# A change to a kernel

A Trainium2 kernel in raw Bass. Each change is traced through the code before it is run; then its result is given, and at the end why.

## The inputs

From the reference program:

~~~python
kernel_name = 'mk_cond_resid_d2_seqx_r8_15dd5c'
~~~

The reference program's inputs, by name, type and shape:

~~~text
x: float32 [128, 32, 512]
itok_B_0_2: int32 [128]
itok_B_78_3631: int32 [128]
L0_cond_W: float32 [512, 512]
L0_cond_lora_A: float32 [5, 512, 32]
L0_cond_lora_B_w: float32 [512, 32]
L1_cond_log_dt: float32 [32]
L1_cond_C: float32 [32, 64, 2]
L1_cond_log_A_real: float32 [32, 64]
L1_cond_A_imag: float32 [32, 64]
L1_cond_D: float32 [32]
~~~

## The kernel

This version passes the check below.

~~~python
from contextlib import ExitStack
import math
import concourse.bass as bass
from concourse import mybir
F32 = mybir.dt.float32
F32R = mybir.dt.float32r
I32 = mybir.dt.int32
ALU = mybir.AluOpType
ACT = mybir.ActivationFunctionType
AX = mybir.AxisListType
P = 128
H = 32
L = 512
CH = L // P
NLAB = 5
RANK = 32
LOW = NLAB * RANK
LORA_SCALING = 0.5
NST = 64
LB = 32
LA = L // LB
HG = P // LA
NG = H // HG
PADK = P + L
TR = 4
FIRST = 2
HALF = L // 2
WA = L + LOW
XG = 4
ACT_KGEN_HEAD = 12
DVE_KGEN_HEAD = 16
PE_KGEN_HEAD = 22
T_HEAD = H - TR
ROUND = 1.5 * 2.0 ** 23
LN2_HI = 0.693145751953125
LN2_LO = 1.42860682030941723e-6
def conditioned_residual(nc, x, lab, length, wa, lora_bt, log_dt, ssm, d_skip, out):
    ctx = ExitStack()
    with ctx:
        def sb(name, shape, dt=F32):
            return ctx.enter_context(nc.sbuf_tensor(name, shape, dt))
        def ps(name, shape):
            return ctx.enter_context(nc.psum_tensor(name, shape, F32))
        def sem(name):
            return ctx.enter_context(nc.semaphore(name))
        x_all = sb("x_all", [P, H, L])
        x_slot = sb("x_slot", [P, TR, L])
        xt_hi = sb("xt_hi", [P, 2, CH, P], F32R)
        xt_lo = sb("xt_lo", [P, 2, CH, P], F32R)
        w_raw = sb("w_raw", [P, CH, WA])
        w_hi = sb("w_hi", [P, CH, WA], F32R)
        w_lo = sb("w_lo", [P, CH, WA], F32R)
        b_raw = sb("b_raw", [3 * RANK, L])
        b_stack = sb("b_stack", [3 * RANK, L], F32R)
        low_stack = sb("low_stack", [3 * RANK, 2, P], F32R)
        waited = sb("waited", [1, TR])
        low_prod = sb("low_prod", [P, LOW])
        low_sel = sb("low_sel", [P, 2, RANK])
        ident = sb("ident", [P, P])
        lab_i = sb("lab_i", [P, 1], I32)
        len_i = sb("len_i", [P, 1], I32)
        lab_f = sb("lab_f", [P, 1])
        lab_neg = sb("lab_neg", [P, 1])
        len_f = sb("len_f", [P, 1])
        lab_iota = sb("lab_iota", [P, NLAB, RANK])
        lab_mask = sb("lab_mask", [P, NLAB, RANK])
        l_iota = sb("l_iota", [P, L])
        len_mask = sb("len_mask", [P, L], I32)
        logs = sb("logs", [P, 2, H])
        prm = sb("prm", [P, 3, H])
        d_row = sb("d_row", [1, H])
        ex = sb("ex", [P, 2, H])
        e_k = sb("e_k", [P, 2, H])
        e_r = sb("e_r", [P, 2, H])
        e_p = sb("e_p", [P, 2, H])
        e_i = sb("e_i", [P, 2, H], I32)
        half_a = sb("half_a", [P, H])
        re_dta = sb("re_dta", [P, H])
        turns = sb("turns", [P, H])
        tmp = sb("tmp", [P, 12, H])
        recip = sb("recip", [P, H])
        ramp_b = sb("ramp_b", [P, LB])
        ramp_a = sb("ramp_a", [P, LA])
        shift = sb("shift", [P, 2])
        sign = sb("sign", [P, 1])
        NQ, NP = H * LB, H * LA
        phase = sb("phase", [P, NQ + 2 * NP + 2 * H])
        whole = sb("whole", [P, NQ + 2 * NP + 2 * H])
        mag = sb("mag", [P, NQ + NP])
        k_d = sb("k_d", [1, H, LA])
        k_one = sb("k_one", [1, HG, LB])
        k_sb = sb("k_sb", [P, NG, HG * LB])
        zeros = sb("zeros", [H, P])
        t_raw = sb("t_raw", [P, TR, L])
        t_hi = sb("t_hi", [P, TR, L], F32R)
        t_lo = sb("t_lo", [P, TR, L], F32R)
        k_pad = nc.dram_tensor("k_pad", (H, PADK), F32).ap()
        xt_ps = [ps(f"xt_ps{i}", [P, CH, P]) for i in range(2)]
        y_ps = [ps(f"y_ps{i}", [P, 2, L]) for i in range(2)]
        y1 = [y[:, :, 0:HALF] for y in y_ps]
        low_ps = [y[:, 1, HALF:HALF + LOW] for y in y_ps]
        y2 = [y_ps[i % 2][:, i // 2, :] for i in range(4)]
        lowt_ps = ps("lowt_ps", [P, L])
        k_ps = ps("k_ps", [P, NG // 2, HG * LB])
        x_load = [sem(f"x_load{i}") for i in range(2)]
        x_here = sem("x_here")
        slot_load = [sem(f"slot_load{i}") for i in range(2)]
        w_load = [sem(f"w_load{c}") for c in range(CH)]
        b_load = sem("b_load")
        idx_load = sem("idx_load")
        prm_load = sem("prm_load")
        t_load = [sem(f"t_load{i}") for i in range(TR)]
        k_stored = sem("k_stored")
        zeros_stored = sem("zeros_stored")
        out_stored = [sem(f"out_stored{i}") for i in range(TR)]
        consts = sem("consts")
        ident_zero = sem("ident_zero")
        w_split = sem("w_split")
        b_split = sem("b_split")
        hi_done = sem("hi_done")
        dve_own = sem("dve_own")
        masks = sem("masks")
        slot_full = sem("slot_full")
        xt_done = sem("xt_done")
        xt_hi_done = sem("xt_hi_done")
        xt_lo_done = sem("xt_lo_done")
        low_done = sem("low_done")
        low_read = sem("low_read")
        sel_done = sem("sel_done")
        lowt_done = sem("lowt_done")
        lowst_hi = sem("lowst_hi")
        lowst_done = sem("lowst_done")
        y_done = sem("y_done")
        y_read = sem("y_read")
        pool_own = sem("pool_own")
        k_args = sem("k_args")
        k_funcs = sem("k_funcs")
        k_den = sem("k_den")
        k_recip = sem("k_recip")
        k_factors = sem("k_factors")
        k_product = sem("k_product")
        k_out = sem("k_out")
        t_hi_done = sem("t_hi_done")
        t_lo_done = sem("t_lo_done")
        block = ctx.enter_context(nc.Block())
        def f32(ap):
            return ap.bitcast(F32)
        @block.sync
        def _(sp):
            def load_x(n):
                sp.dma_start(x_all[:, XG * n:XG * n + XG, :],
                             x[:, XG * n:XG * n + XG, :]).then_inc(x_load[n % 2], 16)
            def x_arrived(n):
                sp.wait_ge(x_load[n % 2], 16 * (n // 2 + 1))
                sp.nop().then_inc(x_here, XG)
            def load_slot(h):
                sp.dma_start(x_slot[:, h:h + 1, :], x[:, h:h + 1, :]).then_inc(slot_load[h], 16)
            def load_w(c):
                sp.dma_start(w_raw[:, c, :], wa[c * P:(c + 1) * P, :]).then_inc(w_load[c], 16)
            load_slot(0)
            load_w(0)
            load_w(1)
            load_slot(1)
            load_w(2)
            load_w(3)
            load_x(0)
            load_x(1)
            for n in range(H // XG):
                x_arrived(n)
                if n + 2 < H // XG:
                    load_x(n + 2)
            sp.wait_ge(k_out, 2)
            for j in range(HG):
                rows = k_pad[j:H:HG, 0:L].rearrange("g (a b) -> a g b", b=LB)
                sp.dma_start(rows, k_sb[LA * j:LA * j + LA, :, LB * j:LB * j + LB]).then_inc(k_stored, 16)
            sp.wait_ge(k_stored, 16 * HG)
            sp.wait_ge(zeros_stored, 16)
            def load_t(k, slot):
                window = bass.AP(k_pad.tensor, k * PADK, [[1, P], [1, L]])
                sp.dma_start(t_raw[:, slot, :], window).then_inc(t_load[slot], 16)
            def store(h, slot):
                sp.wait_ge(y_read, h + H + 1)
                sp.dma_start(out[:, bass.ds(h, 1), :], x_slot[:, slot:slot + 1, :]).then_inc(out_stored[slot], 16)
            for k in range(TR):
                load_t(k, k)
            for k in range(TR, 2 * TR):
                sp.wait_ge(t_lo_done, k - TR + 1)
                load_t(k, k % TR)
            for h in range(FIRST):
                store(h, h)
            with sp.Fori(0, (H - FIRST) // TR - 1) as turn:
                for u in range(TR):
                    h = turn * TR + FIRST + u
                    sp.wait_ge(t_lo_done, h + 3)
                    load_t(h + 2 + TR, (FIRST + u + 2) % TR)
                    store(h, (FIRST + u) % TR)
            for h in range(H - 2 - TR, H):
                store(h, h % TR)
            for slot in range(TR):
                sp.wait_ge(out_stored[slot], 16 * (H // TR))
        @block.gpsimd
        def _(pool):
            own = [0]
            def step(ins):
                own[0] += 1
                ins.then_inc(pool_own, 1)
                pool.wait_ge(pool_own, own[0])
            g = nc.gpsimd
            g.memset(ident[:], 0.0).then_inc(ident_zero, 1)
            g.iota(lab_iota[:], pattern=[[1, NLAB], [0, RANK]], base=0, channel_multiplier=0,
                   allow_small_or_imprecise_dtypes=True).then_inc(consts, 1)
            pool.wait_ge(ident_zero, 1)
            g.affine_select(out=ident[:], in_=ident[:], compare_op=ALU.not_equal, fill=1.0, base=0,
                            pattern=[[-1, P]], channel_multiplier=1).then_inc(consts, 1)
            g.iota(l_iota[:], pattern=[[1, L]], base=0, channel_multiplier=0,
                   allow_small_or_imprecise_dtypes=True).then_inc(consts, 1)
            for half in range(2):
                rows = slice(NST * half, NST * half + NST)
                g.dma_start(logs[rows, 1, :], ssm[:, 0, :]).then_inc(prm_load, 16)
                g.dma_start(prm[rows, :, :], ssm[:, 1:4, :]).then_inc(prm_load, 16)
            g.dma_start(logs[:, 0, :], log_dt.rearrange("(o h) -> o h", o=1).broadcast_to([P, H]))\
                .then_inc(prm_load, 16)
            g.dma_start(d_row[:], d_skip.rearrange("(o h) -> o h", o=1)).then_inc(prm_load, 16)
            step(g.memset(zeros[:], 0.0))
            g.dma_start(k_pad[:, L:PADK], zeros[:]).then_inc(zeros_stored, 16)
            step(g.iota(ramp_b[:], pattern=[[-1, LB]], base=LB - 1, channel_multiplier=0,
                        allow_small_or_imprecise_dtypes=True))
            step(g.iota(ramp_a[:], pattern=[[-LB, LA]], base=LB * (LA - 1), channel_multiplier=0,
                        allow_small_or_imprecise_dtypes=True))
            step(g.memset(shift[:], 0.0))
            step(g.memset(shift[0:NST, 0:1], 0.25))
            step(g.memset(shift[NST:P, 1:2], 0.25))
            step(g.memset(sign[0:NST, :], 1.0))
            step(g.memset(sign[NST:P, :], -1.0))
            step(g.memset(k_d[:], 0.0))
            step(g.memset(k_one[:], 0.0))
            step(g.memset(k_one[:, :, LB - 1:LB], 1.0))
            pool.wait_ge(prm_load, 16 * 6)
            def ts(o, i, s1, s2, op0, op1):
                step(g.tensor_scalar(o, i, s1, s2, op0, op1))
            def tt(o, a, b, op):
                step(g.tensor_tensor(o, a, b, op))
            ts(k_d[:, :, LA - 1], d_row[:], 1.0, 1.0, ALU.add, ALU.mult)
            ts(logs[:], logs[:], -87.0, 88.0, ALU.max, ALU.min)
            ts(e_k[:], logs[:], 1.0 / math.log(2.0), ROUND, ALU.mult, ALU.add)
            ts(e_k[:], e_k[:], 1.0, -ROUND, ALU.mult, ALU.add)
            ts(e_p[:], e_k[:], -LN2_HI, 0.0, ALU.mult, ALU.add)
            tt(e_r[:], logs[:], e_p[:], ALU.add)
            ts(e_p[:], e_k[:], -LN2_LO, 0.0, ALU.mult, ALU.add)
            tt(e_r[:], e_r[:], e_p[:], ALU.add)
            ts(e_p[:], e_r[:], 1.0 / math.factorial(7), 1.0 / math.factorial(6), ALU.mult, ALU.add)
            for n in range(5, -1, -1):
                tt(e_p[:], e_p[:], e_r[:], ALU.mult)
                ts(e_p[:], e_p[:], 1.0, 1.0 / math.factorial(n), ALU.mult, ALU.add)
            ts(e_i[:], e_k[:], 127.0, float(2 ** 23), ALU.add, ALU.mult)
            tt(ex[:], e_p[:], e_i[:].bitcast(F32), ALU.mult)
            dt, neg_re = ex[:, 0, :], ex[:, 1, :]
            a_im, c_re, c_im = prm[:, 0, :], prm[:, 1, :], prm[:, 2, :]
            tt(re_dta[:], dt, neg_re, ALU.mult)
            ts(re_dta[:], re_dta[:], -1.0, 0.0, ALU.mult, ALU.add)
            ts(half_a[:], re_dta[:], 0.5, 0.0, ALU.mult, ALU.add)
            tt(turns[:], a_im, dt, ALU.mult)
            ts(turns[:], turns[:], 1.0 / (2.0 * math.pi), 0.0, ALU.mult, ALU.add)
            def outer(o, v, ramp, n):
                tt(o.rearrange("p (h n) -> p h n", n=n), v.unsqueeze(2).to_broadcast([P, H, n]),
                   ramp.unsqueeze(1).to_broadcast([P, H, n]), ALU.mult)
            q_at, u_at, v_at, s_at = 0, NQ, NQ + NP, NQ + 2 * NP
            outer(phase[:, q_at:u_at], turns[:], ramp_b[:], LB)
            outer(phase[:, u_at:v_at], turns[:], ramp_a[:], LA)
            ts(phase[:, v_at:s_at], phase[:, u_at:v_at], shift[:, 1:2], 1.0, ALU.add, ALU.mult)
            ts(phase[:, q_at:v_at], phase[:, q_at:v_at], shift[:, 0:1], 1.0, ALU.add, ALU.mult)
            ts(phase[:, s_at:s_at + H], turns[:], 0.5, 0.0, ALU.mult, ALU.add)
            ts(phase[:, s_at + H:], turns[:], 1.0, 0.0, ALU.mult, ALU.add)
            ts(whole[:], phase[:], 1.0, ROUND, ALU.mult, ALU.add)
            ts(whole[:], whole[:], 1.0, -ROUND, ALU.mult, ALU.add)
            tt(phase[:], phase[:], whole[:], ALU.subtract)
            outer(mag[:, 0:NQ], re_dta[:], ramp_b[:], LB)
            outer(mag[:, NQ:NQ + NP], re_dta[:], ramp_a[:], LA)
            g.nop().then_inc(k_args, 1)
            pool.wait_ge(k_funcs, 3)
            tanh, sin_half, sin_one = half_a[:], phase[:, s_at:s_at + H], phase[:, s_at + H:]
            q = phase[:, q_at:u_at]
            u, v = phase[:, u_at:v_at], phase[:, v_at:s_at]
            T = [tmp[:, i, :] for i in range(12)]
            tt(T[0], neg_re, neg_re, ALU.mult)
            tt(T[1], a_im, a_im, ALU.mult)
            tt(T[0], T[0], T[1], ALU.add)
            ts(T[1], tanh, -1.0, 1.0, ALU.mult, ALU.add)
            own[0] += 1
            g.tensor_tensor(T[2], T[0], T[1], ALU.mult).then_inc(pool_own, 1)
            pool.wait_ge(pool_own, own[0])
            g.nop().then_inc(k_den, 1)
            ts(T[3], tanh, 1.0, 0.0, ALU.add, ALU.add)
            tt(T[4], sin_half, sin_half, ALU.mult)
            tt(T[4], T[4], T[3], ALU.mult)
            tt(T[4], tanh, T[4], ALU.subtract)
            ts(T[4], T[4], 2.0, 0.0, ALU.mult, ALU.add)
            tt(T[5], T[3], sin_one, ALU.mult)
            tt(T[6], T[5], a_im, ALU.mult)
            tt(T[7], T[4], neg_re, ALU.mult)
            tt(T[6], T[6], T[7], ALU.subtract)
            tt(T[7], T[5], neg_re, ALU.mult)
            tt(T[8], T[4], a_im, ALU.mult)
            tt(T[7], T[7], T[8], ALU.add)
            tt(T[8], c_re, T[6], ALU.mult)
            tt(T[9], c_im, T[7], ALU.mult)
            tt(T[9], T[8], T[9], ALU.add)
            tt(T[8], c_re, T[7], ALU.mult)
            tt(T[10], c_im, T[6], ALU.mult)
            tt(T[10], T[8], T[10], ALU.subtract)
            pool.wait_ge(k_recip, 1)
            ts(recip[:], recip[:], 2.0, 0.0, ALU.mult, ALU.add)
            tt(T[9], T[9], recip[:], ALU.mult)
            ts(T[9], T[9], sign[:], 1.0, ALU.mult, ALU.mult)
            tt(T[10], T[10], recip[:], ALU.mult)
            tt(q, q, mag[:, 0:NQ], ALU.mult)
            tt(u, u, mag[:, NQ:NQ + NP], ALU.mult)
            tt(v, v, mag[:, NQ:NQ + NP], ALU.mult)
            def by_head(o, i, c):
                tt(o.rearrange("p (h n) -> p h n", n=LA), i.rearrange("p (h n) -> p h n", n=LA),
                   c.unsqueeze(2).to_broadcast([P, H, LA]), ALU.mult)
            by_head(u, u, T[9])
            by_head(v, v, T[10])
            own[0] += 1
            g.tensor_tensor(u, u, v, ALU.add).then_inc(pool_own, 1)
            pool.wait_ge(pool_own, own[0])
            g.nop().then_inc(k_factors, 1)
            def split_t(k, slot):
                pool.wait_ge(t_hi_done, k + 1)
                g.tensor_tensor(t_lo[:, slot, :], t_raw[:, slot, :], f32(t_hi[:, slot, :]),
                                ALU.subtract).then_inc(t_lo_done, 1)
            with pool.Fori(0, H // TR) as turn:
                for slot in range(TR):
                    split_t(turn * TR + slot, slot)
        @block.scalar
        def _(act):
            s = nc.scalar
            act.dma_start(lab_i[:], lab.rearrange("(p o) -> p o", o=1)).then_inc(idx_load, 16)
            act.dma_start(len_i[:], length.rearrange("(p o) -> p o", o=1)).then_inc(idx_load, 16)
            for r in range(3):
                act.dma_start(b_raw[r * RANK:(r + 1) * RANK, :], lora_bt).then_inc(b_load, 16)
            def fill_slot(slot, head):
                s.copy(x_slot[:, slot, :], x_all[:, head, :] if isinstance(head, int)
                       else x_all[:, bass.ds(head, 1), :]).then_inc(slot_full, 1)
            def split_xt_hi(step, slot):
                act.wait_ge(xt_done, step + 1)
                s.copy(xt_hi[:, slot, :, :], xt_ps[slot][:]).then_inc(xt_hi_done, 1)
            def split_t_hi(k, slot, turn):
                act.wait_ge(t_load[slot], 16 * (turn + 1))
                s.copy(t_hi[:, slot, :], t_raw[:, slot, :]).then_inc(t_hi_done, 1)
            def split_w_hi(c):
                act.wait_ge(w_load[c], 16)
                s.copy(w_hi[:, c, :], w_raw[:, c, :]).then_inc(hi_done, 1)
            split_xt_hi(0, 0)
            split_w_hi(0)
            split_w_hi(1)
            split_w_hi(2)
            split_w_hi(3)
            split_xt_hi(1, 1)
            act.wait_ge(b_load, 48)
            s.mul(b_stack[:], b_raw[:], LORA_SCALING).then_inc(hi_done, 1)
            act.wait_ge(x_here, 3)
            fill_slot(0, 2)
            def pass1(h, p, to_pass2=None):
                act.wait_ge(xt_done, h + 2)
                if to_pass2 is None:
                    act.wait_ge(x_here, h + 4)
                    fill_slot(1 - p, h + 3)
                else:
                    act.wait_ge(y_read, to_pass2 + 1)
                    fill_slot(to_pass2, to_pass2)
                act.wait_ge(lowt_done, h + 1)
                s.copy(low_stack[0:RANK, p, :], lowt_ps[0:RANK, 0:P]).then_inc(lowst_hi, 1)
                s.copy(low_stack[2 * RANK:3 * RANK, p, :], lowt_ps[0:RANK, 0:P]).then_inc(lowst_hi, 1)
                act.wait_ge(y_done, h + 1)
                split_xt_hi(h + 2, p)
            def heads(first, last):
                with act.Fori(first // 2, last // 2) as pair:
                    for u in range(2):
                        pass1(pair * 2 + u, u, None)
            heads(0, ACT_KGEN_HEAD)
            act.wait_ge(k_args, 1)
            s.activation(half_a[:], half_a[:], ACT.Tanh).then_inc(k_funcs, 1)
            s.activation(mag[:], mag[:], ACT.Exp).then_inc(k_funcs, 1)
            heads(ACT_KGEN_HEAD, ACT_KGEN_HEAD + 2)
            s.activation(phase[:], phase[:], ACT.Sin, scale=2.0 * math.pi).then_inc(k_funcs, 1)
            heads(ACT_KGEN_HEAD + 2, PE_KGEN_HEAD)
            for half in range(2):
                act.wait_ge(k_product, half + 1)
                s.copy(k_sb[:, half * NG // 2:(half + 1) * NG // 2, :], k_ps[:]).then_inc(k_out, 1)
                heads(PE_KGEN_HEAD + 2 * half, PE_KGEN_HEAD + 2 * half + 2)
            heads(PE_KGEN_HEAD + 4, T_HEAD)
            for h in range(T_HEAD, H):
                pass1(h, h % 2, None if h + 3 < H else h + 3 - H)
                split_t_hi(h - T_HEAD, h - T_HEAD, 0)
            def pass2(h, u, turn=None):
                if h is not H - 1:
                    act.wait_ge(y_done, h + H)
                    split_xt_hi(h + H + 1, (u + 1) % 2)
                if turn is not None:
                    slot = (u + 2) % TR
                    split_t_hi(h + 2, slot, turn + 1)
                    act.wait_ge(out_stored[slot], (turn + 1) * 16)
                    fill_slot(slot, h + 2)
            pass2(1, 1)
            fill_slot(3, 3)
            with act.Fori(0, (H - FIRST) // TR) as turn:
                for u in range(TR):
                    pass2(turn * TR + FIRST + u, (FIRST + u) % TR, turn)
            pass2(H - 2, (H - 2) % TR)
        @block.tensor
        def _(pe):
            mm = nc.tensor.matmul
            def transposes(step, slot, ring):
                if not (isinstance(step, int) and step < 2):
                    pe.wait_ge(slot_full, step - 1)
                if not (isinstance(step, int) and step < 2):
                    pe.wait_ge(xt_lo_done, step - 1)
                for c in range(CH):
                    last = nc.tensor.transpose(xt_ps[slot][:, c, :], x_slot[:, ring, c * P:(c + 1) * P],
                                               ident[:])
                last.then_inc(xt_done, 1)
            def pass1(h, p):
                first = isinstance(h, int) and h == 0
                pe.wait_ge(xt_hi_done, h + 1)
                pe.wait_ge(xt_lo_done, h + 1)
                if not (isinstance(h, int) and h < 2):
                    pe.wait_ge(y_read, h - 1)
                def products(bank, c, n):
                    o = y_ps[p][:, bank, 0:n]
                    w = slice(bank * HALF, bank * HALF + n)
                    mm(o, xt_hi[:, p, c, :], w_hi[:, c, w], start=(c == 0), stop=False,
                       skip_group_check=True)
                    mm(o, xt_hi[:, p, c, :], w_lo[:, c, w], start=False, stop=False,
                       skip_group_check=True)
                    return mm(o, xt_lo[:, p, c, :], w_hi[:, c, w], start=False, stop=False,
                              skip_group_check=True)
                for c in range(CH):
                    if first:
                        pe.wait_ge(w_split, c + 1)
                    last = products(1, c, WA - HALF)
                last.then_inc(low_done, 1)
                for c in range(CH):
                    if c == CH - 1:
                        pe.wait_ge(sel_done, h + 1)
                        if not first:
                            pe.wait_ge(lowst_done, h)
                        nc.tensor.transpose(lowt_ps[0:RANK, 0:P], low_sel[:, p, :], ident[:])\
                            .then_inc(lowt_done, 1)
                    products(0, c, HALF)
                transposes(h + 2, p, p)
                pe.wait_ge(lowst_done, h + 1)
                if first:
                    pe.wait_ge(b_split, 1)
                for bank in range(2):
                    last = mm(y_ps[p][:, bank, 0:HALF], low_stack[:, p, :],
                              b_stack[:, bank * HALF:(bank + 1) * HALF], start=False, stop=True,
                              skip_group_check=True)
                last.then_inc(y_done, 1)
            def heads(first, last):
                with pe.Fori(first // 2, last // 2) as pair:
                    for u in range(2):
                        pass1(pair * 2 + u, u)
            pe.wait_ge(consts, 3)
            pe.wait_ge(slot_load[0], 16)
            transposes(0, 0, 0)
            pe.wait_ge(slot_load[1], 16)
            transposes(1, 1, 1)
            pass1(0, 0)
            pass1(1, 1)
            heads(2, PE_KGEN_HEAD)
            pe.wait_ge(k_factors, 1)
            for half in range(2):
                if half:
                    pe.wait_ge(k_out, half)
                for g in range(half * NG // 2, (half + 1) * NG // 2):
                    o = k_ps[:, g % (NG // 2), :]
                    pq = phase[:, NQ + g * HG * LA:NQ + (g + 1) * HG * LA]
                    mm(o, pq, phase[:, g * HG * LB:(g + 1) * HG * LB], start=True, stop=False)
                    last = mm(o, k_d[:, g * HG:(g + 1) * HG, :].rearrange("o h a -> o (h a)"),
                              k_one[:].rearrange("o h b -> o (h b)"), start=False, stop=True)
                last.then_inc(k_product, 1)
                heads(PE_KGEN_HEAD + 2 * half, PE_KGEN_HEAD + 2 * half + 2)
            heads(PE_KGEN_HEAD + 4, H - 2)
            pass1(H - 2, 0)
            pass1(H - 1, 1)
            def pass2(h, u, ahead=True):
                p = u % 2
                if ahead:
                    transposes(h + H + 1, 1 - p, (u + 1) % TR)
                pe.wait_ge(xt_hi_done, h + H + 1)
                pe.wait_ge(xt_lo_done, h + H + 1)
                pe.wait_ge(t_hi_done, h + 1)
                pe.wait_ge(t_lo_done, h + 1)
                pe.wait_ge(y_read, h + H - 1 if isinstance(h, int) and h < 2 else h + H - 3)
                for c in range(CH):
                    o, t = y2[u][:, 0:L - c * P], slice(c * P, L)
                    mm(o, xt_hi[:, p, c, :], t_hi[:, u, t], start=(c == 0), stop=False)
                    mm(o, xt_hi[:, p, c, :], t_lo[:, u, t], start=False, stop=False)
                    last = mm(o, xt_lo[:, p, c, :], t_hi[:, u, t], start=False, stop=(c == CH - 1))
                last.then_inc(y_done, 1)
            pass2(0, 0, ahead=False)
            pass2(1, 1)
            with pe.Fori(0, (H - FIRST) // TR) as turn:
                for u in range(TR):
                    pass2(turn * TR + FIRST + u, (FIRST + u) % TR)
            pass2(H - 2, (H - 2) % TR)
            pass2(H - 1, (H - 1) % TR, ahead=False)
        @block.vector
        def _(dve):
            v = nc.vector
            own = [0]
            def step(ins):
                own[0] += 1
                ins.then_inc(dve_own, 1)
                dve.wait_ge(dve_own, own[0])
            def split_xt_lo(st, slot):
                dve.wait_ge(xt_hi_done, st + 1)
                v.tensor_tensor(xt_lo[:, slot, :, :], xt_ps[slot][:], f32(xt_hi[:, slot, :, :]),
                                ALU.subtract).then_inc(xt_lo_done, 1)
            dve.wait_ge(idx_load, 32)
            step(v.tensor_copy(lab_f[:], lab_i[:]))
            step(v.tensor_copy(len_f[:], len_i[:]))
            step(v.tensor_scalar(lab_neg[:], lab_f[:], 0.0, float(NLAB), ALU.is_lt, ALU.mult))
            step(v.tensor_tensor(lab_f[:], lab_f[:], lab_neg[:], ALU.add))
            step(v.tensor_scalar(lab_f[:], lab_f[:], 0.0, float(NLAB - 1), ALU.max, ALU.min))
            dve.wait_ge(consts, 3)
            v.tensor_scalar(lab_mask[:], lab_iota[:], lab_f[:], None, ALU.is_equal).then_inc(masks, 1)
            v.tensor_scalar(len_mask[:], l_iota[:], len_f[:], None, ALU.is_lt).then_inc(masks, 1)
            split_xt_lo(0, 0)
            for c in range(CH):
                dve.wait_ge(hi_done, c + 1)
                v.tensor_tensor(w_lo[:, c, :], w_raw[:, c, :], f32(w_hi[:, c, :]), ALU.subtract)\
                    .then_inc(w_split, 1)
            split_xt_lo(1, 1)
            dve.wait_ge(hi_done, CH + 1)
            lo = slice(2 * RANK, 3 * RANK)
            v.scalar_tensor_tensor(b_stack[lo, :], b_raw[lo, :], LORA_SCALING, f32(b_stack[lo, :]),
                                   ALU.mult, ALU.subtract).then_inc(b_split, 1)
            dve.wait_ge(masks, 1)
            def pass1(h, p):
                dve.wait_ge(low_done, h + 1)
                v.tensor_tensor(low_prod[:], low_ps[p], lab_mask[:].rearrange("p l r -> p (l r)"),
                                ALU.mult).then_inc(low_read, 1)
                dve.wait_ge(low_read, h + 1)
                v.tensor_reduce(low_sel[:, p, :], low_prod[:].rearrange("p (l r) -> p r l", l=NLAB),
                                AX.X, ALU.add).then_inc(sel_done, 1)
                dve.wait_ge(lowst_hi, 2 * h + 2)
                v.tensor_tensor(low_stack[RANK:2 * RANK, p, :], lowt_ps[0:RANK, 0:P],
                                f32(low_stack[0:RANK, p, :]), ALU.subtract).then_inc(lowst_done, 1)
                dve.wait_ge(y_done, h + 1)
                xh = x_all[:, bass.ds(h, 1), :].rearrange("p o (b n) -> p (o b) n", b=2)
                v.tensor_tensor(xh, y1[p], xh, ALU.add).then_inc(y_read, 1)
                split_xt_lo(h + 2, p)
            def heads(first, last):
                with dve.Fori(first // 2, last // 2) as pair:
                    for u in range(2):
                        pass1(pair * 2 + u, u)
            heads(0, DVE_KGEN_HEAD)
            dve.wait_ge(k_den, 1)
            v.reciprocal(recip[:], tmp[:, 2, :]).then_inc(k_recip, 1)
            heads(DVE_KGEN_HEAD, H)
            def pass2(h, u, ahead=True):
                if ahead:
                    split_xt_lo(h + H + 1, (u + 1) % 2)
                dve.wait_ge(y_done, h + H + 1)
                v.memset(waited[:, u:u + 1], 0.0)
                dve.wait_ge(masks, 2)
                v.copy_predicated(x_slot[:, u, :], len_mask[:], y2[u][:, ::-1]).then_inc(y_read, 1)
            pass2(0, 0, ahead=False)
            pass2(1, 1)
            with dve.Fori(0, (H - FIRST) // TR) as turn:
                for u in range(TR):
                    pass2(turn * TR + FIRST + u, (FIRST + u) % TR)
            pass2(H - 2, (H - 2) % TR)
            pass2(H - 1, (H - 1) % TR, ahead=False)
def kernel(x, itok_B_0_2, itok_B_78_3631, L0_cond_W, L0_cond_lora_A, L0_cond_lora_B_w,
           L1_cond_log_dt, L1_cond_C, L1_cond_log_A_real, L1_cond_A_imag, L1_cond_D):
    import numpy as np
    import concourse.bacc as bacc
    from concourse.bass_utils import run_bass_kernel_spmd
    C = np.asarray(L1_cond_C)
    ssm = np.stack([np.asarray(L1_cond_log_A_real).T, np.asarray(L1_cond_A_imag).T,
                    C[:, :, 0].T, C[:, :, 1].T], axis=1)
    arrays = {
        "x": np.asarray(x),
        "lab": np.asarray(itok_B_0_2),
        "length": np.asarray(itok_B_78_3631),
        "wa": np.concatenate([np.asarray(L0_cond_W).T,
                              np.asarray(L0_cond_lora_A).transpose(1, 0, 2).reshape(L, LOW)], axis=1),
        "lora_bt": np.asarray(L0_cond_lora_B_w).T,
        "log_dt": np.asarray(L1_cond_log_dt),
        "ssm": ssm,
        "d_skip": np.asarray(L1_cond_D),
    }
    arrays = {"in_" + k: np.ascontiguousarray(v) for k, v in arrays.items()}
    nc = bacc.Bacc("TRN2", target_bir_lowering=False, num_devices=1)
    args = [nc.dram_tensor(k, v.shape, mybir.dt.from_np(v.dtype), kind="ExternalInput").ap()
            for k, v in arrays.items()]
    out = nc.dram_tensor("out_0", (P, H, L), F32, kind="ExternalOutput").ap()
    conditioned_residual(nc, *args, out)
    r = run_bass_kernel_spmd(nc, [arrays], core_ids=[0])
    return r.results[0]["out_0"]
~~~

## The check

Each version is built for the chip and then run in the instruction-level simulator with its race detector on. The run must end, and the outputs must be finite and agree with the reference within bounds. A version can fail by a data race, a semaphore race, a deadlock, NaN or inf, wrong values, a read of memory that it has not written, or a refusal by the build. The simulator fills memory that was never written with NaN and refuses most reads of bytes that still belong to an earlier tile.

## Change 1, to the kernel above

~~~diff
--- before.py
+++ after.py
@@ -22,15 +22,16 @@
 HG = P // LA
 NG = H // HG
 PADK = P + L
-TR = 4
-FIRST = 2
+TR = 6
+FIRST, TURNS = 4, 4
+LAST = FIRST + TURNS * TR
 HALF = L // 2
 WA = L + LOW
 XG = 4
 ACT_KGEN_HEAD = 12
 DVE_KGEN_HEAD = 16
 PE_KGEN_HEAD = 22
-T_HEAD = H - TR
+T_HEAD = H - 4
 ROUND = 1.5 * 2.0 ** 23
 LN2_HI = 0.693145751953125
 LN2_LO = 1.42860682030941723e-6
@@ -99,7 +100,7 @@
         y_ps = [ps(f"y_ps{i}", [P, 2, L]) for i in range(2)]
         y1 = [y[:, :, 0:HALF] for y in y_ps]
         low_ps = [y[:, 1, HALF:HALF + LOW] for y in y_ps]
-        y2 = [y_ps[i % 2][:, i // 2, :] for i in range(4)]
+        y2 = [y[:, 0, :] for y in y_ps]
         lowt_ps = ps("lowt_ps", [P, L])
         k_ps = ps("k_ps", [P, NG // 2, HG * LB])
         x_load = [sem(f"x_load{i}") for i in range(2)]
@@ -129,6 +130,7 @@
         sel_done = sem("sel_done")
         lowt_done = sem("lowt_done")
         lowst_hi = sem("lowst_hi")
+        lowst_hi2 = sem("lowst_hi2")
         lowst_done = sem("lowst_done")
         y_done = sem("y_done")
         y_read = sem("y_read")
@@ -183,21 +185,21 @@
                 sp.dma_start(out[:, bass.ds(h, 1), :], x_slot[:, slot:slot + 1, :]).then_inc(out_stored[slot], 16)
             for k in range(TR):
                 load_t(k, k)
-            for k in range(TR, 2 * TR):
+            for k in range(TR, FIRST + 4):
                 sp.wait_ge(t_lo_done, k - TR + 1)
                 load_t(k, k % TR)
             for h in range(FIRST):
                 store(h, h)
-            with sp.Fori(0, (H - FIRST) // TR - 1) as turn:
+            with sp.Fori(0, TURNS) as turn:
                 for u in range(TR):
                     h = turn * TR + FIRST + u
-                    sp.wait_ge(t_lo_done, h + 3)
-                    load_t(h + 2 + TR, (FIRST + u + 2) % TR)
+                    sp.wait_ge(t_lo_done, h - 1)
+                    load_t(h + 4, (FIRST + u + 4) % TR)
                     store(h, (FIRST + u) % TR)
-            for h in range(H - 2 - TR, H):
+            for h in range(LAST, H):
                 store(h, h % TR)
             for slot in range(TR):
-                sp.wait_ge(out_stored[slot], 16 * (H // TR))
+                sp.wait_ge(out_stored[slot], 16 * len(range(slot, H, TR)))
         @block.gpsimd
         def _(pool):
             own = [0]
@@ -332,6 +334,8 @@
             with pool.Fori(0, H // TR) as turn:
                 for slot in range(TR):
                     split_t(turn * TR + slot, slot)
+            for k in range(H // TR * TR, H):
+                split_t(k, k % TR)
         @block.scalar
         def _(act):
             s = nc.scalar
@@ -371,7 +375,9 @@
                     fill_slot(to_pass2, to_pass2)
                 act.wait_ge(lowt_done, h + 1)
                 s.copy(low_stack[0:RANK, p, :], lowt_ps[0:RANK, 0:P]).then_inc(lowst_hi, 1)
-                s.copy(low_stack[2 * RANK:3 * RANK, p, :], lowt_ps[0:RANK, 0:P]).then_inc(lowst_hi, 1)
+                act.wait_ge(lowst_hi, h + 1)
+                s.copy(low_stack[2 * RANK:3 * RANK, p, :], f32(low_stack[0:RANK, p, :]))\
+                    .then_inc(lowst_hi2, 1)
                 act.wait_ge(y_done, h + 1)
                 split_xt_hi(h + 2, p)
             def heads(first, last):
@@ -393,21 +399,28 @@
             for h in range(T_HEAD, H):
                 pass1(h, h % 2, None if h + 3 < H else h + 3 - H)
                 split_t_hi(h - T_HEAD, h - T_HEAD, 0)
-            def pass2(h, u, turn=None):
-                if h is not H - 1:
-                    act.wait_ge(y_done, h + H)
-                    split_xt_hi(h + H + 1, (u + 1) % 2)
-                if turn is not None:
-                    slot = (u + 2) % TR
-                    split_t_hi(h + 2, slot, turn + 1)
-                    act.wait_ge(out_stored[slot], (turn + 1) * 16)
-                    fill_slot(slot, h + 2)
+            def pass2(h, u):
+                act.wait_ge(y_done, h + H)
+                split_xt_hi(h + H + 1, (u + 1) % 2)
             pass2(1, 1)
             fill_slot(3, 3)
-            with act.Fori(0, (H - FIRST) // TR) as turn:
+            for h in range(2, FIRST):
+                pass2(h, h)
+                split_t_hi(h + 2, h + 2, 0)
+                fill_slot(h + 2, h + 2)
+            with act.Fori(0, TURNS) as turn:
                 for u in range(TR):
-                    pass2(turn * TR + FIRST + u, (FIRST + u) % TR, turn)
-            pass2(H - 2, (H - 2) % TR)
+                    h = turn * TR + FIRST + u
+                    pass2(h, (FIRST + u) % TR)
+                    split_t_hi(h + 2, u, turn + 1)
+                    act.wait_ge(out_stored[u], (turn + 1) * 16)
+                    fill_slot(u, h + 2)
+            for h in range(LAST, H - 1):
+                pass2(h, h % TR)
+                if h + 2 < H:
+                    split_t_hi(h + 2, (h + 2) % TR, (h + 2) // TR)
+                    act.wait_ge(out_stored[(h + 2) % TR], (h + 2) // TR * 16)
+                    fill_slot((h + 2) % TR, h + 2)
         @block.tensor
         def _(pe):
             mm = nc.tensor.matmul
@@ -440,15 +453,15 @@
                         pe.wait_ge(w_split, c + 1)
                     last = products(1, c, WA - HALF)
                 last.then_inc(low_done, 1)
-                for c in range(CH):
-                    if c == CH - 1:
-                        pe.wait_ge(sel_done, h + 1)
-                        if not first:
-                            pe.wait_ge(lowst_done, h)
-                        nc.tensor.transpose(lowt_ps[0:RANK, 0:P], low_sel[:, p, :], ident[:])\
-                            .then_inc(lowt_done, 1)
+                for c in range(CH - 1):
                     products(0, c, HALF)
+                pe.wait_ge(sel_done, h + 1)
+                if not first:
+                    pe.wait_ge(lowst_done, h)
+                nc.tensor.transpose(lowt_ps[0:RANK, 0:P], low_sel[:, p, :], ident[:]).then_inc(lowt_done, 1)
+                products(0, CH - 1, HALF)
                 transposes(h + 2, p, p)
+                pe.wait_ge(lowst_hi2, h + 1)
                 pe.wait_ge(lowst_done, h + 1)
                 if first:
                     pe.wait_ge(b_split, 1)
@@ -492,20 +505,20 @@
                 pe.wait_ge(xt_lo_done, h + H + 1)
                 pe.wait_ge(t_hi_done, h + 1)
                 pe.wait_ge(t_lo_done, h + 1)
-                pe.wait_ge(y_read, h + H - 1 if isinstance(h, int) and h < 2 else h + H - 3)
+                pe.wait_ge(y_read, h + H - 1)
                 for c in range(CH):
-                    o, t = y2[u][:, 0:L - c * P], slice(c * P, L)
+                    o, t = y2[p][:, 0:L - c * P], slice(c * P, L)
                     mm(o, xt_hi[:, p, c, :], t_hi[:, u, t], start=(c == 0), stop=False)
                     mm(o, xt_hi[:, p, c, :], t_lo[:, u, t], start=False, stop=False)
                     last = mm(o, xt_lo[:, p, c, :], t_hi[:, u, t], start=False, stop=(c == CH - 1))
                 last.then_inc(y_done, 1)
-            pass2(0, 0, ahead=False)
-            pass2(1, 1)
-            with pe.Fori(0, (H - FIRST) // TR) as turn:
+            for h in range(FIRST):
+                pass2(h, h, ahead=h > 0)
+            with pe.Fori(0, TURNS) as turn:
                 for u in range(TR):
                     pass2(turn * TR + FIRST + u, (FIRST + u) % TR)
-            pass2(H - 2, (H - 2) % TR)
-            pass2(H - 1, (H - 1) % TR, ahead=False)
+            for h in range(LAST, H):
+                pass2(h, h % TR, ahead=h < H - 1)
         @block.vector
         def _(dve):
             v = nc.vector
@@ -545,7 +558,7 @@
                 dve.wait_ge(low_read, h + 1)
                 v.tensor_reduce(low_sel[:, p, :], low_prod[:].rearrange("p (l r) -> p r l", l=NLAB),
                                 AX.X, ALU.add).then_inc(sel_done, 1)
-                dve.wait_ge(lowst_hi, 2 * h + 2)
+                dve.wait_ge(lowst_hi, h + 1)
                 v.tensor_tensor(low_stack[RANK:2 * RANK, p, :], lowt_ps[0:RANK, 0:P],
                                 f32(low_stack[0:RANK, p, :]), ALU.subtract).then_inc(lowst_done, 1)
                 dve.wait_ge(y_done, h + 1)
@@ -566,14 +579,14 @@
                 dve.wait_ge(y_done, h + H + 1)
                 v.memset(waited[:, u:u + 1], 0.0)
                 dve.wait_ge(masks, 2)
-                v.copy_predicated(x_slot[:, u, :], len_mask[:], y2[u][:, ::-1]).then_inc(y_read, 1)
-            pass2(0, 0, ahead=False)
-            pass2(1, 1)
-            with dve.Fori(0, (H - FIRST) // TR) as turn:
+                v.copy_predicated(x_slot[:, u, :], len_mask[:], y2[u % 2][:, ::-1]).then_inc(y_read, 1)
+            for h in range(FIRST):
+                pass2(h, h, ahead=h > 0)
+            with dve.Fori(0, TURNS) as turn:
                 for u in range(TR):
                     pass2(turn * TR + FIRST + u, (FIRST + u) % TR)
-            pass2(H - 2, (H - 2) % TR)
-            pass2(H - 1, (H - 1) % TR, ahead=False)
+            for h in range(LAST, H):
+                pass2(h, h % TR, ahead=h < H - 1)
 def kernel(x, itok_B_0_2, itok_B_78_3631, L0_cond_W, L0_cond_lora_A, L0_cond_lora_B_w,
            L1_cond_log_dt, L1_cond_C, L1_cond_log_A_real, L1_cond_A_imag, L1_cond_D):
     import numpy as np
~~~

### Trace

1. Hunks in order.
- Constants: TR 4→6 (x_slot, t_raw, t_hi, t_lo, waited, t_load, out_stored), FIRST=4, TURNS=4, LAST=28, T_HEAD stays 28.
- `y2` becomes bank 0 of each `y_ps`, two entries.
- New semaphore `lowst_hi2`.
- SP: prefetch, loop and tail indices, final waits.
- Pool: tail splits k=30, 31.
- ACT pass1: third block of `low_stack` copied from SBUF, not `lowt_ps`.
- ACT pass2: prologue, loop and tail rewritten.
- PE pass1: the c loop is unrolled around the transpose; a `lowst_hi2` wait is added.
- PE pass2: y_read threshold, `y2[p]`, loop bounds.
- DVE: `lowst_hi` threshold, `y2[u % 2]`, bounds.

2. Space. Bytes per partition: x_all 65536, x_slot 12288, xt pair 8192, three w tensors 32256, the two b tensors 4096, low_stack 1024, low_prod/low_sel/ident/waited 1432, label and length scalars 20, label iota and mask 1280, length iota and mask 4096, logs/prm/d_row 768, exponent set 1280, half_a/re_dta/turns 384, tmp and recip 1664, ramps/shift/sign 204, phase/whole/mag 23040, k_d/k_one/k_sb 7168, zeros 512, three t tensors 36864. The total is 202104. The Trainium skill's SBUF page gives about 208 KiB usable, 212992, so over 10 KB remains. PSUM is unchanged: 2+4+1+1 = 8 banks.

3. ACT low stack. `lowst_hi` now rises once per head, so `act.wait_ge(lowst_hi, h + 1)` is met exactly by the first copy of head h. The second copy then reads completed SBUF bytes, already rounded to F32R, so the copied value is the same. Partitions 0:32 in and 64:96 out are legal starts for ScalarE, and the output keeps dtype F32R.

4. Can ACT and DVE meet in the `lowt_ps` bank? ACT's only read precedes the `lowst_hi` increment, and DVE waits `lowst_hi, h + 1`. The PSUM page's collision rule is therefore kept. The next transpose waits `lowst_done, h` (previous head), which follows DVE's read, which follows ACT's read.

5. Can the PE matmul read the third block too soon? `pe.wait_ge(lowst_hi2, h + 1)` covers 64:96. `lowst_done` covers 32:64 and, through DVE's wait, 0:32. Overwrite at head h+2, same p: ACT has waited `y_done, h + 1`, after the matmul, and that matmul followed DVE's read. Closed.

6. PE pass1 order: products 0..2, waits, transpose, product 3, then transposes. This is the old sequence. `start=(c == 0)` on each bank is unaffected.

7. Pass 2 banks. Head h uses `y_ps[h%2]` bank 0; TR and FIRST are even, so u parity equals h parity. y_read reaches 32 after pass 1 and H+j+1 after pass-2 head j. `pe.wait_ge(y_read, h + H - 1)`: h=0 wants 31, meaning pass-1 head 30 (y_ps[0]) was read; h=1 wants 32, head 31; h=10 wants 41, head 8; h=31 wants 62, head 29. Each is the last reader of that bank. The c=0 matmul covers all 512 columns with start; later ones accumulate on prefixes. DVE reads the same tensor through `y2[u % 2]`.

8. SP loads. k=0..5 go to slots 0..5; k=6, 7 wait t_lo_done 1, 2 and go to slots 0, 1. Loop first trip h=4: wait 3, load k=8 into (4+0+4)%6=2; k=2 has been split, count 3. Middle h=16 (turn 2, u 0): wait 15, load 20 into slot 2; old k=14 has count 15. Last h=27: wait 26, load 31 into (4+5+4)%6=1; old k=25 has count 26. Since t_lo follows t_hi, both readers of `t_raw` are done. Stores run 0..3, 4..27, 28..31. Final waits: slots 0 and 1 have 6 stores, the rest 5, as `len(range(slot, H, TR))` gives.

9. ACT prologue. pass1 heads 28..31 split k=0..3 and fill heads 0, 1, 2 into slots 0, 1, 2 from h=29, 30, 31. `pass2(1, 1)` waits y_done 33 and splits step 34; PE's pass2(1) transposes step 34 from ring 2. `fill_slot(3,3)` makes slot_full 34, wanted by step 35. h=2 and 3 split k=4, 5 from initially loaded slots and fill virgin slots 4, 5. x_all heads 3..5 are final because y_done 33 implies y_read at least 31.

10. ACT loop. h=4: t slot 0, `t_load[0]` ≥ 32 (k=0, 6), `out_stored[0]` ≥ 16 (head 0), fill head 6. h=16 (turn 2, u 0): k=18, t_load[0] ≥ 64 (0, 6, 12, 18), out_stored[0] ≥ 48 (0, 6, 12). h=27: k=29 slot 5, t_load[5] ≥ 80, out_stored[5] ≥ 64 (5, 11, 17, 23). Tail h=28, 29: k=30, 31 in slots 0, 1, t_load ≥ 96, out_stored ≥ 80. h=30 only splits step 63. All counts agree.

11. Does `split_t_hi(h+2)` overwrite a t_hi still in use? Its slot held k=h-4. ACT has waited `y_done, h + H`, meaning pass-2 head h-1 finished, and PE needed t_lo of h-4 earlier, so pool has read it too. Pool's rewrite of t_lo follows t_hi_done and inherits that order. Its loop covers k=0..29 and the tail slots 0, 1.

12. Are x_slot refills safe? The slot's store waits the DVE predicated copy, which waits y_done of a head issued after the transposes; out_stored covers the DMA read. One store and one load per slot semaphore are in flight at a time, because the next is issued only after the full count was consumed, so the DMA page's sharing hazard does not arise.

13. Deadlock? ACT pass2(h) needs load h+2, issued by SP at trip h-2 after store(h-3); that needs DVE pass2(h-3), and t_lo count h-3, k=h-4. It also needs store(h-4). DVE pass2(h-3) needs ACT's step h+H-2, done in ACT pass2(h-3). PE pass2(h) begins with a transpose needing slot_full h+H, fill of head h+1 in ACT pass2(h-1). PE's y_read wait reaches DVE pass2(h-2), which needs ACT pass2(h-2). Every edge of ACT and PE goes to an earlier head, or to a transpose already issued; within a head DVE waits for ACT's split and PE's matmuls, and SP's store for DVE's copy. At h=4 SP needs only t_lo 3 and stores 0, 1: satisfied. No cycle.

14. xt buffers: DVE and ACT still split step h+H+1 after y_done h+H, and DVE ranges with `ahead=h > 0` and `h < H - 1` match PE's transposes for steps 34..63 exactly once.

15. Weighing: the riskiest new access is PE's reuse of a y bank after two heads; `pe.wait_ge(y_read, h + H - 1)` closes it. The six-slot ring closes through `out_stored[u]`. No fault was found, so the forecast is a pass, with small residual doubt over the dense ring counts.

Verdict before the run: it passes the check (chance of passing: 91 in 100).

### Result

The version passed the check.

## Why change 1 passed

A near version failed with a data race:

~~~text
PsumBankConflict: PSUM bank conflict (core 0): DVE READ(lowt_ps) and the earlier Activation READ(lowt_ps) both use PSUM bank 6, partitions 0-31, and nothing orders them: the earlier instruction is Activation instruction #16 and engine DVE is only synchronized with Activation instructions through #15.
Prior Instruction I-514 : ACT TensorCopy out=[dt.float32r@low_stack_set+16384:[[256, 32], [1, 128]]] in=[dt.float32@lowt_ps_set:[[512, 32], [1, 128]]]  update:S[lowst_hi]++1
[cut]
~~~

From that version to this one:

~~~diff
--- before.py
+++ after.py
@@ -131,4 +131,5 @@
         lowt_done = sem("lowt_done")
         lowst_hi = sem("lowst_hi")
+        lowst_hi2 = sem("lowst_hi2")
         lowst_done = sem("lowst_done")
         y_done = sem("y_done")
@@ -375,5 +376,7 @@
                 act.wait_ge(lowt_done, h + 1)
                 s.copy(low_stack[0:RANK, p, :], lowt_ps[0:RANK, 0:P]).then_inc(lowst_hi, 1)
-                s.copy(low_stack[2 * RANK:3 * RANK, p, :], lowt_ps[0:RANK, 0:P]).then_inc(lowst_hi, 1)
+                act.wait_ge(lowst_hi, h + 1)
+                s.copy(low_stack[2 * RANK:3 * RANK, p, :], f32(low_stack[0:RANK, p, :]))\
+                    .then_inc(lowst_hi2, 1)
                 act.wait_ge(y_done, h + 1)
                 split_xt_hi(h + 2, p)
@@ -456,9 +459,8 @@
                 if not first:
                     pe.wait_ge(lowst_done, h)
-                    pe.wait_ge(lowst_hi, 2 * h)
                 nc.tensor.transpose(lowt_ps[0:RANK, 0:P], low_sel[:, p, :], ident[:]).then_inc(lowt_done, 1)
                 products(0, CH - 1, HALF)
                 transposes(h + 2, p, p)
-                pe.wait_ge(lowst_hi, 2 * h + 2)
+                pe.wait_ge(lowst_hi2, h + 1)
                 pe.wait_ge(lowst_done, h + 1)
                 if first:
@@ -557,5 +559,5 @@
                 v.tensor_reduce(low_sel[:, p, :], low_prod[:].rearrange("p (l r) -> p r l", l=NLAB),
                                 AX.X, ALU.add).then_inc(sel_done, 1)
-                dve.wait_ge(lowst_hi, 2 * h + 1)
+                dve.wait_ge(lowst_hi, h + 1)
                 v.tensor_tensor(low_stack[RANK:2 * RANK, p, :], lowt_ps[0:RANK, 0:P],
                                 f32(low_stack[0:RANK, p, :]), ALU.subtract).then_inc(lowst_done, 1)
~~~

The easiest place to break was the `lowt_ps` bank, which ACT and DVE both read for each head. In the passing version ACT reads it once, in the copy that increments `lowst_hi`. The other copy takes `f32(low_stack[0:RANK, p, :])` from SBUF after `act.wait_ge(lowst_hi, h + 1)`. DVE's `dve.wait_ge(lowst_hi, h + 1)` therefore stands behind ACT's only read of the bank.

The near version made both copies from `lowt_ps` but released DVE at `2 * h + 1`, after the first. I-514 writes `low_stack_set+16384` at 256 elements per partition, which is partition 64: the second copy. It is Activation #16, and DVE was ordered only through #15, likely the first copy. The DVE read is cut from the message; it is likely the subtract into `low_stack[RANK:2 * RANK, p, :]`.

The rule comes from the message and from the Trainium skill's PSUM page: two engines must not touch one bank and quadrant unordered, reads against reads included. The kernel before the change also read the bank twice on ACT, but `dve.wait_ge(lowst_hi, 2 * h + 2)` covered both reads. That the near version would collide on a chip was not run; the page reports colliding reads returning wrong data.

The trace in hindsight. The forecast was right. Step 4 decided it: ACT's only `lowt_ps` read precedes the increment on which DVE waits. Step 5 closes the matching matmul read through `lowst_hi2`.

Step 13 is false in "At h=4 SP needs only t_lo 3 and stores 0, 1". With `FIRST` = 4, `for h in range(FIRST): store(h, h)` issues stores 0 to 3 before the loop, so trip 4 comes after four stores. No cycle follows: ACT's h=4 work needs load 6, issued before any store, and store 0.

Step 15 ranked the y bank as riskiest; the near run points to the bank of step 4. Recounts of 202104 bytes, the slot indices and the semaphore counts hold. The passing run settles the residual doubt over ring counts for the simulator only.

To carry over. When a PSUM tile is read by two engines and a semaphore's increments or thresholds are changed, check that the second engine's wait covers every read of that bank by the first, not just the read that makes its operand.
